# A change to a kernel

A Trainium2 kernel in raw Bass. Each change is traced through the code before it is run; then its result is given, and at the end why.

## The inputs

From the reference program:

~~~python
kernel_name = 'mk_perceiver_d2_seqx_r4_09e98b'
~~~

The reference program's inputs, by name, type and shape:

~~~text
x: float32 [8, 64, 256]
ctx_1024: float32 [8, 1024, 256]
fside_Bx16xSxS2_0: float32 [8, 16, 64, 1024]
L0_xattn_Wq: float32 [256, 256]
L0_xattn_Wk: float32 [256, 256]
L0_xattn_Wv: float32 [256, 256]
L0_xattn_Wo: float32 [256, 256]
L0_xattn_W1: float32 [1024, 256]
L0_xattn_b1: float32 [1024]
L0_xattn_W2: float32 [256, 1024]
L0_xattn_b2: float32 [256]
L0_xattn_g1: float32 [256]
L0_xattn_be1: float32 [256]
L0_xattn_g2: float32 [256]
L0_xattn_be2: float32 [256]
L0_attn_Ww: float32 [256, 256]
L0_attn_Wr: float32 [256, 256]
L0_attn_decay: float32 [4]
L0_attn_log_alpha: float32 [4]
L0_ffn_Wg: float32 [8, 256, 1024]
L0_ffn_Wu: float32 [8, 256, 1024]
L0_ffn_Wd: float32 [8, 1024, 256]
L1_xattn_Wq: float32 [256, 1024]
L1_xattn_Wkv: float32 [256, 2048]
L1_xattn_Wout: float32 [1024, 256]
L1_xattn_bout: float32 [256]
L1_attn_W_qkv: float32 [768, 256]
L1_attn_W_proj: float32 [256, 256]
L1_attn_b_proj: float32 [256]
L1_attn_ln_gamma: float32 [256]
L1_attn_ln_beta: float32 [256]
L1_attn_spatial_centers: float32 [256, 2]
L1_ffn_Wr: float32 [8, 256]
L1_ffn_br: float32 [8]
L1_ffn_W1: float32 [8, 1024, 256]
L1_ffn_b1: float32 [8, 1024]
L1_ffn_W2: float32 [8, 256, 1024]
L1_ffn_b2: float32 [8, 256]
~~~

## The kernel

This version passes the check below. Parts that the changes do not touch are left out, as marked.

~~~python
import numpy as np
import concourse.bass as bass
from concourse import mybir
from concourse.alu_op_type import AluOpType as ALU
F32 = mybir.dt.float32
F32R = mybir.dt.float32r
ACT = mybir.ActivationFunctionType
AX = mybir.AxisListType
P = 128
B, S, D = 8, 64, 256
TOK = B * S
NT = TOK // P
KC = D // P
KEYS = 1024
KT = KEYS // P
# ... lines 16 to 22 stand in the diff
XH, XD = 16, 64
GRP, GI = 8, 8
GM = KEYS // S
EPS = 1e-5
BIG = 1e30
def const_layout():
    p = np.arange(P)[:, None]
    c = np.arange(P)[None, :]
    c8 = np.arange(8)[None, :]
    i, j = np.arange(S)[None, :], p % S
    parts = {
# ... lines 34 to 36 left out
        "pick64": (p % 64 == np.arange(64)[None, :]),
        "half2": ((p % 32) // DK == np.arange(2)[None, :]),
        "group": np.where(p % GI == c % GI, 0.0, -BIG),
        "upper": i > j,
        "dist": np.where(i > j, i - j, 0),
        "low0": (j % 2 == 1) & (i == j - 1),
# ... lines 43 to 55 stand in the diff
        parts[f"up{k}"] = (i // (2 * s) == j // (2 * s)) & (i // s % 2 == 1) & (j // s % 2 == 0)
    at, where, cols = 0, {}, []
    for name, a in parts.items():
        a = np.asarray(a, np.float32)
        where[name] = (at, at + a.shape[1])
        at += a.shape[1]
# ... lines 62 to 66 left out
TILES = [("T", 4, 0), ("T", 4, 1), ("T", 5, 0), ("T", 5, 1), ("K", 2), ("T", 6, 1), ("T", 6, 0), ("T", 7, 1),
# ... lines 68 to 74 left out
    if tile[0] == "T" and tile[1] >= 4:
        return b - 1
    return b
class Chain:
    def __init__(self, eng, sem):
        self.eng, self.sem, self.base, self.n = eng, sem, 0, 0
    def add(self, ins):
        self.n += 1
        return ins.then_inc(self.sem, 1)
    def sync(self):
        self.eng.wait_ge(self.sem, self.base + self.n)
    def step(self, ins):
        self.add(ins)
        self.sync()
    def enter(self, i, per):
        self.before, self.per = self.base + self.n, per
        self.base, self.n = i * per + self.before, 0
    def leave(self, times):
        assert self.n == self.per, self.n
        self.base, self.n = self.before + times * self.per, 0
def perceiver(nc, A, out):
    sems = {}
    def sem(name):
        if name not in sems:
            sems[name] = nc.alloc_semaphore(name)
        return sems[name]
    def sb(name, *shape):
        return nc.alloc_sbuf_tensor(name, [P, *shape], F32)
# ... lines 103 to 117 stand in the diff
    PS = nc.alloc_psum_tensor("PS", [P, 8, 512], F32)
    def C(name):
        a, b = CONST_AT[name]
        return consts[:, a:b]
    class Carve:
        def __init__(self, at=0):
            self.at = at
        def __call__(self, *shape):
            n = int(np.prod(shape))
            v = arena[:, self.at:self.at + n]
            self.at += n
            assert self.at <= 36000, self.at
            if len(shape) == 1:
                return v
            names = "abcd"[:len(shape)]
            return v.rearrange(f"p ({' '.join(names)}) -> p {' '.join(names)}",
                               **{k: s for k, s in zip(names[1:], shape[1:])})
    def carve_r(carve, name, *shape):
        carve.at += -(arena_base // 4 + carve.at) % 8
        t = nc.alloc_sbuf_tensor_at(name, [P, *shape], F32R, offset=arena_base + 4 * carve.at)
        carve.at += int(np.prod(shape))
        assert carve.at <= 36000, carve.at
        return t
    def wide(ap):
        return ap.bitcast(F32)
    def bank(n, k=1):
        return PS[:, n:n + k, :].rearrange("p a b -> p (a b)")
    def bcast(ap, axis, shape):
        return ap.unsqueeze(axis).to_broadcast([ap.shape[0], *shape])
# ... lines 147 to 159 left out
    ca.at = after_w
# ... lines 161 to 179 left out
    MT, IT, T, TT, X = (cb(MH, NT, S) for _ in range(5))
# ... lines 181 to 195 left out
    after_wo1 = cd.at
    wq1, wkT1 = cd(KC, FF), cd(FC, D)
    hT_flat = hT[:].rearrange("p a b -> p (a b)")
# ... lines 199 to 201 left out
    after_ub = cd.at
    Ub0 = [Ub[:, 0], tmp_tok[:].rearrange("p a b -> p (a b)").rearrange("p (g n) -> p g n", g=GRP)]
    Z, PTx = cd(2, 4, P), cd(2, 4, P)
    qs1 = cd(2, TOK)
    mx1, rs1, ri1 = cd(2, 4), cd(2, 4), cd(2, 4)
# ... lines 207 to 245 stand in the diff
    def ln_dve(dve, ch, k, src, dst, signal=None):
        ch.sync()
        for t in range(NT):
# ... lines 249 to 259 left out
    def ln_act(act, k):
        act.wait_ge(sem("ln_var"), NT * k + 1)
        act.activation(std, mv[:, :, 1], ACT.Sqrt, bias=eps).then_inc(sem("ln_std"), 1)
# ... lines 263 to 270 left out
    def warm(pe, b, n):
        for _ in range(n):
            pe.matmul(PS[:, b, 0:D], C("ident"), consts[:, 0:D], start=True, stop=True)
    def tr_dve(dve, k, dst, b0=0, affine=None):
        dve.wait_ge(sem("tr_ps"), 2 * k - 1)
        if affine:
            dve.tensor_scalar(dst[:, 0], bank(b0), cols[:, 0:1], cols[:, 2:3], ALU.mult,
                              ALU.add).then_inc(sem("tr_sb"), 1)
        else:
            dve.tensor_copy(dst[:, 0], bank(b0)).then_inc(sem("tr_sb"), 1)
    def tr_act(act, k, dst, b0=0, affine=None):
        act.wait_ge(sem("tr_ps"), 2 * k)
        if affine:
            act.activation(dst[:, 1], bank(b0 + 1), ACT.Identity, scale=cols[:, 1:2],
                           bias=cols[:, 3:4]).then_inc(sem("tr_sb"), 1)
        else:
            act.copy(dst[:, 1], bank(b0 + 1)).then_inc(sem("tr_sb"), 1)
    def split_act(act, k, b0=0):
        act.wait_ge(sem("tr_ps"), 2 * k)
        for kc in range(KC):
            act.copy(xnT_h[:, kc], bank(b0 + kc)).then_inc(sem("tr_h"), 1)
    def split_dve(dve, n, b0=0):
        for kc in range(KC):
            dve.wait_ge(sem("tr_h"), 2 * n + kc - 1)
# ... lines 295 to 317 left out
    with nc.Block() as block:
        @block.sync
        def _(sp):
            sp.dma_start(x_tok[:], A["x"].rearrange("(t p) d -> p t d", p=P)).then_inc(sem("in_x"), 16)
            sp.dma_start(consts[:], A["consts"]).then_inc(sem("in_const"), 16)
            def w_in(dst, src, s):
                sp.dma_start(dst, src.rearrange("(k p) n -> p k n", p=P)).then_inc(sem(s), 16)
# ... lines 325 to 327 left out
            def context_in(b, first=False):
                if not first:
                    sp.wait_ge(sem("a_cl"), b * 2)
# ... lines 331 to 333 left out
            def bias_in(b, u, first=False):
                if not first:
                    for g in range(2):
                        sp.wait_ge(sem(f"a_tps{g}"), b * 8 + u - 7)
# ... lines 338 to 353 left out
            sp.wait_ge(sem("a_wkv"), 1)
            w_in(wo0, A["wo0"], "in_wo0")
            sp.wait_ge(sem("a_ot"), 2 * B + 1)
# ... lines 357 to 360 left out
            sp.wait_ge(sem("a2_o"), 2)
            with sp.Fori(0, NEXP // 2) as i:
                for e2 in range(2):
                    sp.wait_ge(sem("c_wl"), i * 16 + 8 * e2 + 8)
# ... lines 365 to 367 left out
            sp.wait_ge(sem("c_dn"), 4 + 8 * NEXP)
# ... lines 369 to 372 left out
            with sp.Fori(0, B // 2) as i:
                for j in range(2):
                    b = i * 2 + j
                    sp.wait_ge(sem("d_sim"), b * 2 + 1)
# ... lines 377 to 379 left out
                    sp.wait_ge(sem("d_w"), b * 4 + 1)
                    settle(sp)
                    sp.dma_start(ctxG[j], A["ctxG"][bass.ds(b, 1)].rearrange("a p g n -> p (a g) n"))\
                      .then_inc(sem(f"d_ctxG{j}"), 16)
            for dc in range(KC):
# ... lines 385 to 390 stand in the diff
            sp.wait_ge(sem("x_tok"), 6)
            sp.dma_start(out.rearrange("(t p) d -> p t d", p=P), x_tok[:]).then_inc(sem("stored"), 16)
            sp.wait_ge(sem("stored"), 16)
        @block.gpsimd
        def _(pool):
            def context(b, i, first=False):
# ... lines 397 to 400 left out
                for ki in range(KC):
                    pool.tensor_copy(ctx_h[i][:, ki], ctxT0[:, ki]).then_inc(sem("a_ch"), 1)
                context_low(b, i)
            def context_low(b, i):
                for ki in range(KC):
                    pool.wait_ge(sem("a_ch"), b * 2 + ki + 1)
# ... lines 407 to 425 left out
            pool.dma_start(cols[:], A["cols"]).then_inc(sem("in_vecs"), 16)
            pool.dma_start(vecs[:], A["vecs"].partition_broadcast(P)).then_inc(sem("in_vecs"), 16)
            def masked(name):
                return bcast(C(name), 1, (NT, S))
            for h in range(MH):
                pool.wait_ge(sem("b_t"), h + 1)
                pool.tensor_tensor(TT[:, h], MT[:, h], masked("up0"), ALU.mult).then_inc(sem("b_pool"), 1)
                pool.wait_ge(sem("b_pool"), 2 * h + 1)
                pool.tensor_tensor(TT[:, h], masked("pick64"), TT[:, h], ALU.subtract).then_inc(sem("b_pool"), 1)
# ... lines 435 to 442 left out
            pool.wait_ge(sem("d_ue0"), 2 * FC)
            def grouped(i, j):
# ... lines 445 to 447 left out
                pool.tensor_copy(Ub0[j].rearrange("p g (h i) -> p g h i", i=GI),
                                 U[:, 0, :, bass.ds(b * S, S)].rearrange("p h (g i) -> p g h i", i=GI))\
                    .then_inc(sem("d_ub0"), 1)
            pool.wait_ge(sem("d_ub0"), 1)
            grouped(0, 1)
            with pool.Fori(1, B // 2) as i:
# ... lines 454 to 460 stand in the diff
                        pool.wait_ge(sem("e_y"), 1)
                    else:
                        pool.wait_ge(sem("e_yown"), 4 * i + n)
                    pool.tensor_tensor(pair(y_tok, i), pair(y_tok, i), vec(v), ALU.mult if n == 0 else ALU.add)\
                        .then_inc(sem("e_yown"), 1)
                pool.wait_ge(sem("e_yown"), 4 * i + 3)
# ... lines 467 to 478 stand in the diff
            pe.sem_inc(sem("d_w"), 5)
            pe.sem_inc(sem("d_t"), 2)
            pe.sem_inc(sem("c_dn"), 4)
            pe.wait_ge(sem("in_const"), 16)
            tr_pe(pe, 1, xn_tok)
# ... lines 484 to 490 left out
            def tile_free(b, *tile, first=False, last_batch=False, tail=False):
                at, early = TILES.index(tile), False
                while True:
                    at -= 3
                    if at < 0:
                        if early:
                            return
                        at, early = at + len(TILES), True
# ... lines 499 to 546 left out
                n = tile_bank("T", u, g)
# ... lines 548 to 551 left out
            def weighted(b, kc):
                if kc == 0:
                    pe.wait_ge(sem("a_vev"), b * 4 + 4)
                for g in range(2):
                    pe.wait_ge(sem(f"a_tev{g}"), b * 8 + 4 * kc + 4)
                pe.wait_ge(sem("a_ot"), b * 2 + kc + 1)
# ... lines 558 to 643 left out
            halves = [slice(0, S), slice(S, P)]
# ... lines 645 to 707 left out
            def down(i, s, start=False, stop=False):
                pe.wait_ge(sem("c_hl"), i * 16 + s + 1)
                for t in range(NT):
                    tk = slice(t * P, (t + 1) * P)
                    last = mm3(pe, PS[:, 4 + t, 0:D], (h_h[:, s % 4, tk], h_l[:, s % 4, tk]),
                               (w_h[:, s % 4, 4 * P:], w_l[:, s % 4, 4 * P:]), start, stop)
                last.then_inc(sem("c_dn"), 1)
# ... lines 715 to 772 left out
            def sums(i, j):
# ... lines 774 to 780 left out
                for hf in range(2):
                    pe.wait_ge(sem("d_te"), b * 2 + hf + 1)
                    for dc in range(KC):
# ... lines 784 to 788 left out
                        last.then_inc(sem("d_w"), 1)
# ... lines 790 to 801 left out
            for c in range(FC):
# ... lines 803 to 809 left out
                last.then_inc(sem("d_o"), 1)
            pe.wait_ge(sem("d_oe"), FC)
            tok_mm(pe, hT, wo1, 2, sem("d_out"))
# ... lines 813 to 861 left out
            def weighted(t):
                def at(kc):
                    return kc * D + (t % 2) * P
                for kc in range(KC):
                    for j in range(4):
                        pe.matmul(PS[32 * j:32 * j + 32, 2 * (t // 2) + 1, at(kc):at(kc) + P], C("pair32"),
                                  PT[:, t, 2 * j + kc, :], start=True, stop=True)
                for kc in range(KC):
                    for b2 in range(2):
# ... lines 871 to 877 stand in the diff
            turned(1)
            turned(2)
# ... lines 880 to 888 left out
            for t in range(NT):
# ... lines 890 to 894 left out
                if t % 2:
                    last.then_inc(sem("e_out"), 1)
# ... lines 897 to 901 left out
            for t in range(NT):
                for ki in range(KC):
                    last = pe.matmul(PS[:, 2, t * NEXP:(t + 1) * NEXP], xnT[:, ki, t * P:(t + 1) * P],
                                     wrt[:, ki, :], start=ki == 0, stop=ki == KC - 1)
            last.then_inc(sem("f_log"), 1)
            warm(pe, 7, 4)
            pe.wait_ge(sem("f_oh8"), 1)
            counts = lambda a, b: PS[:, 4, a * NEXP:b * NEXP]
            chose = lambda a, b: oh8[:, a:b, :].rearrange("p t e -> p (t e)")
            pe.matmul(counts(0, NT + 1), zero8, C("column")[:, 0:(NT + 1) * NEXP], start=True, stop=False)
            pe.matmul(counts(0, NT), C("earlier"), chose(0, NT), start=False, stop=False)
            for back in range(1, NT + 1):
                last = pe.matmul(counts(back, NT + 1), C("ones"), chose(0, NT + 1 - back), start=False,
                                 stop=back == NT)
            last.then_inc(sem("f_count"), 1)
# ... lines 917 to 978 stand in the diff
            ln_act(act, 1)
            def context(ki):
                act.wait_ge(sem("a_ctx_in"), 16)
                act.copy(ctx_h[0][:, ki], ctxT0[:, ki]).then_inc(sem("a_ch"), 1)
            tr_act(act, 1, xnT)
            act.wait_ge(sem("in_wkv0"), 32)
            act.copy(wk_h[:], wk0).then_inc(sem("a_wkvh"), 1)
            act.copy(wv_h[:], wv0).then_inc(sem("a_wkvh"), 1)
            context(0)
            context(1)
            for mo in range(KC):
                act.wait_ge(sem("a_qps"), mo + 1)
                act.mul(qT0[:, mo], bank(2 + mo), DK ** -0.5).then_inc(sem("a_qsb"), 1)
            for mo in range(KC):
                act.wait_ge(sem("a_qsb"), mo + 1)
                act.copy(q_h[:, mo], qT0[:, mo]).then_inc(sem("a_qh"), 1)
# ... lines 995 to 1010 left out
                act.copy(pT[:, u % 4, 4:8, :].rearrange("p a b -> p (a b)"), bank(tile_bank("T", u, 1)))\
# ... lines 1012 to 1084 left out
            for k in range(1, LEVELS):
                for h in range(MH):
                    act.wait_ge(sem("b_x"), 4 * (k - 1) + h + 1)
                    act.copy(X[:, h].rearrange("p a b -> p (a b)"), PS[:, h, 0:NT * S]).then_inc(sem("b_xsb"), 1)
            for i in range(2):
                act.wait_ge(sem("b_vn"), i + 1)
                act.copy(two(vnew, i), bank(4 + i)).then_inc(sem("b_vnsb"), 1)
            tr_act(act, 5, aT)
            ln_act(act, 5)
            def weights(i, s):
# ... lines 1095 to 1097 left out
                act.copy(w_h[:, s % 4, :], stage[s // 8 % 2][:, s % 8, :]).then_inc(sem("c_wh"), 1)
            def experts(i, last_two=False):
                for s in range(16):
# ... lines 1101 to 1106 left out
                    act.copy(h_h[:, s % 4, :], hm[:, s % 2, :]).then_inc(sem("c_hh"), 1)
# ... lines 1108 to 1122 left out
            for c in range(FC):
                if c + 1 < FC:
                    queries(c + 1)
                for h2 in range(2):
                    act.wait_ge(sem("d_u1"), 2 * c + h2 + 1)
                    act.copy(U[:, 1, 2 * c + h2, :], bank(3 + 2 * h2)).then_inc(sem("d_ue1"), 1)
            act.wait_ge(sem("d_ue0"), 2 * FC)
# ... lines 1130 to 1138 left out
            def transposed(b):
                for hf in range(2):
                    act.wait_ge(sem("d_t"), b * 2 + hf + 3)
                    act.copy(PTx[:, hf].rearrange("p a b -> p (a b)"), bank(2 + hf)).then_inc(sem("d_te"), 1)
            def summed(b):
                for hf in range(2):
                    act.wait_ge(sem("d_w"), b * 4 + hf * 2 + 7)
# ... lines 1146 to 1155 left out
            for c in range(FC):
                act.wait_ge(sem("d_o"), c + 1)
                act.copy(hT[:, c, :], bank(c % 2)).then_inc(sem("d_oe"), 1)
# ... lines 1159 to 1163 left out
            act.mul(qTe[:, 0], bank(4), DK ** -0.5).then_inc(sem("e_qsb"), 1)
            act.wait_ge(sem("e_qk"), 3)
            act.mul(qTe[:, 1], bank(6), DK ** -0.5).then_inc(sem("e_qsb"), 1)
            act.wait_ge(sem("e_qk"), 4)
# ... lines 1168 to 1177 stand in the diff
                z = Ze[:, t].rearrange("p a b -> p (a b)")
                act.activation(z, z, ACT.Exp).then_inc(sem("e_e"), 1)
            def turned(t):
# ... lines 1181 to 1189 left out
            exps(3)
            turned(2)
            act.wait_ge(sem("e_t"), 7)
# ... lines 1193 to 1231 stand in the diff
            dve.sem_inc(sem("a_ot"), 1)
            dve.sem_inc(sem("d_z"), 2)
            dve.sem_inc(sem("d_we0"), 2)
# ... lines 1235 to 1240 left out
            ln_dve(dve, ch, 1, x_tok, xn_tok, sem("tr_src"))
            tr_dve(dve, 1, xnT)
            def key(b, n):
                c = slice((n % 2) * 512, (n % 2 + 1) * 512)
                dve.wait_ge(sem("a_kh"), b * 4 + n + 1)
                dve.tensor_tensor(kT_l[:, n // 2, c], bank(tile_bank("K", n)), wide(kT_h[:, n // 2, c]),
                                  ALU.subtract).then_inc(sem("a_kl"), 1)
# ... lines 1248 to 1252 left out
            def inverse(b, kc):
                dve.wait_ge(sem("a_exp"), b * 8 + 4 * kc + 4)
                ch.step(dve.reciprocal(rinv0, rsum0[:, 4 * kc:4 * kc + 4]))
                dve.tensor_tensor(rdiag, bcast(rinv0, 2, (4, 32)), bcast(C("pair32"), 1, (4, 32)),
                                  ALU.mult).then_inc(sem("a_rl"), 1)
            def outputs(b, kc):
                dve.wait_ge(sem("a_pv"), b * 2 + kc + 1)
# ... lines 1260 to 1280 left out
                dve.tensor_copy(pT[:, u % 4, 0:4, :].rearrange("p a b -> p (a b)"), bank(tile_bank("T", u, 0)))\
# ... lines 1282 to 1391 left out
            blocks = lambda b: PS[:, b, 0:NT * S].rearrange("p (t c) -> p t c", t=NT)
# ... lines 1393 to 1450 left out
            ln_dve(dve, ch, 6, x_tok, xn_tok, sem("tr_src"))
# ... lines 1452 to 1477 left out
            def summed(b):
                for hf in range(2):
                    dve.wait_ge(sem("d_w"), b * 4 + hf * 2 + 6)
# ... lines 1481 to 1484 left out
            dve.wait_ge(sem("d_ue1"), 2 * FC)
# ... lines 1486 to 1502 left out
            for i in range(2):
                dve.wait_ge(sem("d_out"), i + 1)
# ... lines 1505 to 1508 left out
            ln_dve(dve, ch, 7, x_tok, xn_tok, sem("tr_src"))
            tr_dve(dve, 8, xnT)
            ln_stats(dve, ch, xn_tok, range(NT))
            ln_dve(dve, ch, 8, xn_tok, y_tok).then_inc(sem("e_y"), 1)
# ... lines 1513 to 1522 stand in the diff
                    .rearrange("p j (c k) -> p j c k", k=S)
                m4 = mxe[:, t].rearrange("p (j c) -> p j c", j=4)
                dve.wait_ge(sem("e_s"), 2 * (t // 2) + 2)
                ch.step(dve.reduce_max(m4, s4, axis=AX.X))
                dve.tensor_tensor(Ze[:, t].rearrange("p (j c) k -> p j c k", j=4), s4, bcast(m4, 3, (4, 4, S)),
                                  ALU.subtract).then_inc(sem("e_z"), 1)
            def output(n):
# ... lines 1530 to 1533 left out
                dve.tensor_tensor(aT[:, :, tk], num, rie[:, :, tk], ALU.mult).then_inc(sem("e_a"), 1)
# ... lines 1535 to 1541 left out
            for i in range(2):
                dve.wait_ge(sem("e_out"), i + 1)
# ... lines 1544 to 1547 left out
            ln_dve(dve, ch, 9, x_tok, xn_tok, sem("tr_src"))
            tr_dve(dve, 9, xnT)
            dve.wait_ge(sem("f_log"), 1)
            router_b = bcast(vecs[:, V_RBR, 0:NEXP], 1, (NT, NEXP))
            ch.step(dve.tensor_tensor(logit, PS[:, 2, 0:NT * NEXP].rearrange("p (t e) -> p t e", t=NT), router_b,
                                      ALU.add))
            ch.step(dve.reduce_max(top, logit, axis=AX.X))
            ch.step(dve.tensor_tensor(eq8, logit, bcast(top, 2, (NT, NEXP)), ALU.is_equal))
# ... lines 1556 to 1619 stand in the diff
            ch.sync()
            dve.sem_inc(sem("x_tok"), 1)
def kernel(**inputs):
# ... lines 1623 to 1656 left out
    A, sent = {}, {}
    for k, v in arrays.items():
        v = np.ascontiguousarray(v)
        sent[f"in_{k}"] = v
        A[k] = nc.dram_tensor(f"in_{k}", v.shape, mybir.dt.from_np(v.dtype), kind="ExternalInput").ap()
# ... lines 1662 to 1665 left out
~~~

## The check

Each version is built for the chip and then run in the instruction-level simulator with its race detector on. The run must end, and the outputs must be finite and agree with the reference within bounds. A version can fail by a data race, a semaphore race, a deadlock, NaN or inf, wrong values, a read of memory that it has not written, or a refusal by the build. The simulator fills memory that was never written with NaN and refuses most reads of bytes that still belong to an earlier tile.

## Change 1, to the kernel above

~~~diff
--- before.py
+++ after.py
@@ -16,7 +16,9 @@
 H, DK = 16, 16
 FF, FC = 1024, 8
 NEXP = 8
-NB = NT + NEXP - 1
+BLK = 64
+OVER = TOK // BLK - 1
+PAIRS = NEXP // 2 + (OVER + 1) // 2
 ROW1 = KC * FF + FC * D + FC
 MH, MD = 4, 64
 LEVELS = 6
@@ -43,13 +45,14 @@
         "first": np.broadcast_to(8.0 - c8, (P, 8)),
         "ones": np.ones((P, P)),
         "earlier": (p < c),
-        "column": np.broadcast_to(c, (P, P)),
+        "column": np.broadcast_to(np.arange(2 * P), (P, 2 * P)),
         "row": p,
-        "full": np.broadcast_to(P * np.arange(NT), (P, NT)),
-        "before": np.broadcast_to((P * (c8.T > c8)).reshape(1, -1), (P, NEXP * NEXP)),
-        "upto": np.broadcast_to((P * (c8.T >= c8)).reshape(1, -1), (P, NEXP * NEXP)),
-        "block": np.broadcast_to(P * np.arange(NB), (P, NB)),
-        "slot": p + P * np.arange(NB),
+        "base": np.broadcast_to(BLK * c8, (P, NEXP)),
+        "full": np.broadcast_to(BLK * np.arange(1, OVER + 1), (P, OVER)),
+        "before": np.broadcast_to((BLK * (c8.T > c8)).reshape(1, -1), (P, NEXP * NEXP)),
+        "upto": np.broadcast_to((BLK * (c8.T >= c8)).reshape(1, -1), (P, NEXP * NEXP)),
+        "block": np.broadcast_to(BLK * np.arange(OVER), (P, OVER)),
+        "slot": np.where(np.arange(PAIRS) < PAIRS - 1, p + P * np.arange(PAIRS), p % BLK + P * np.arange(PAIRS)),
     }
     for k in range(LEVELS):
         s = 2 ** k
@@ -103,15 +106,20 @@
     consts = sb("consts", CONST.shape[1])
     x_tok = sb("x_tok", NT, D)
     xn_tok = sb("xn_tok", NT, D)
+    y_tok_at = nc.sbuf_base
     y_tok = sb("y_tok", NT, D)
+    tmp_tok_at = nc.sbuf_base
     tmp_tok = sb("tmp_tok", NT, D)
     xnT = sb("xnT", KC, TOK)
+    aT_at = nc.sbuf_base
     aT = sb("aT", KC, TOK)
     vecs = sb("vecs", NVEC, D)
     cols = sb("cols", 12 + 2 * MH)
     small = sb("small", 256)
     hT = sb("hT", FC, TOK)
+    xnT_h_at = nc.sbuf_base
     xnT_h = nc.alloc_sbuf_tensor("xnT_h", [P, KC, TOK], F32R)
+    xnT_l_at = nc.sbuf_base
     xnT_l = nc.alloc_sbuf_tensor("xnT_l", [P, KC, TOK], F32R)
     arena_base = nc.sbuf_base
     arena = sb("arena", 36000)
@@ -207,39 +215,47 @@
     ce = Carve()
     qTe = ce(KC, TOK)
     kz = ce(KC, 2, TOK)
-    Ze = ce(NT, H, S)
     PT = ce(NT, H // 2, P)
-    mxe, rie = ce(NT, H), ce(KC, TOK)
-    assert ce.at <= after_wo1
+    mxe = ce(NT, H)
+    Ze = hT_flat.rearrange("p (t h k) -> p t h k", t=NT, h=H)
+    rie = tmp_tok[:].rearrange("p a b -> p (a b)").rearrange("p (k n) -> p k n", k=KC)
+    after_e = ce.at
     ce = Carve(after_wo1)
     wqkv, wproj = ce(KC, 3 * D), ce(KC, D)
-    ce.at = after_wo1 + 2 * KC * FF
-    vpair = ce(B, H // 2, 2, DK)
-    assert ce.at <= after_ub
-    cf = Carve()
-    wblk = cf(3, ROW1)
-    wf1 = [wblk[:, j, 0:KC * FF].rearrange("p (k n) -> p k n", k=KC) for j in range(3)]
-    wf2 = [wblk[:, j, KC * FF:KC * FF + FC * D].rearrange("p (k n) -> p k n", k=FC) for j in range(3)]
-    bf1 = [wblk[:, j, KC * FF + FC * D:] for j in range(3)]
+    vpair = [nc.alloc_sbuf_tensor_at(f"vpair{n}", [P, B // 2, H // 2, 2, DK], F32, offset=at)
+             for n, at in enumerate((xnT_h_at, xnT_l_at))]
+    assert after_e + 3 * ROW1 <= after_wo1 and 36000 - 3 * ROW1 >= ce.at
+    homes = [36000 - (3 - n) * ROW1 for n in range(3)] + [after_e + n * ROW1 for n in range(3)]
+    homes += [0, 36000 - 4 * ROW1]
+    assert after_e + 3 * ROW1 <= homes[7]
+    wblk = [arena[:, at:at + ROW1] for at in homes]
+    wf1 = [w[:, 0:KC * FF].rearrange("p (k n) -> p k n", k=KC) for w in wblk]
+    wf2 = [w[:, KC * FF:KC * FF + FC * D].rearrange("p (k n) -> p k n", k=FC) for w in wblk]
+    bf1 = [w[:, KC * FF + FC * D:] for w in wblk]
+    cf = Carve(ROW1)
     wrt, b2f = cf(KC, NEXP), cf(D)
     logit, eq8, oh8 = cf(NT, NEXP), cf(NT, NEXP), cf(NT, NEXP)
     top = cf(NT)
-    ohT8 = cf(TOK)
-    over, blocks8 = cf(NEXP, NT), cf(NEXP)
+    over, blocks8 = cf(NEXP, OVER), cf(NEXP)
     ends3, ends, starts3, starts = cf(NEXP, NEXP), cf(NEXP), cf(NEXP, NEXP), cf(NEXP)
-    ended, owner, owner_row = cf(NB, NEXP), cf(NB), cf(NB)
-    place3, place = cf(NT, NEXP), cf(NT)
-    rel_place = cf(NB, NT)
+    ended, owner, owner_row = cf(OVER, NEXP), cf(OVER), cf(OVER)
+    rank3, rank, beyond = cf(NT, NEXP), cf(NT), cf(NT)
+    base3, base, start3, start = cf(NT, NEXP), cf(NT), cf(NT, NEXP), cf(NT)
+    first_place, place, rel_place = cf(NT), cf(NT), cf(3, NT)
     placed = cf(NT, P)
-    placeT = cf(TOK)
-    xg = cf(KC, P)
-    hb = cf(FC, P)
-    xn_h, xn_l = carve_r(cf, "xn_h", NT, D), carve_r(cf, "xn_l", NT, D)
-    pick = carve_r(cf, "pick", 3, NT, P)
-    pickT = carve_r(cf, "pickT", 3, TOK)
     yb_h, yb_l = carve_r(cf, "yb_h", D), carve_r(cf, "yb_l", D)
-    rows = nc.alloc_sbuf_tensor_at("rows", [P, NB], mybir.dt.int32, offset=arena_base + 4 * cf.at)
-    cf(NB)
+    rows = nc.alloc_sbuf_tensor_at("rows", [P, OVER], mybir.dt.int32, offset=arena_base + 4 * cf.at)
+    cf(OVER)
+    assert cf.at <= after_e
+    hb = hT_flat[:, 0:FC * P].rearrange("p (c n) -> p c n", c=FC)
+    xg = hT_flat[:, FC * P:FC * P + KC * 2 * P].rearrange("p (k n) -> p k n", k=KC)
+    ohT8, placeT = hT_flat[:, 2048:2048 + TOK], hT_flat[:, 2560:2560 + TOK]
+    def by_tile(ap):
+        return ap.rearrange("p a b -> p (a b)").rearrange("p (t d) -> p t d", t=NT)
+    xn_h, xn_l = by_tile(xnT_h[:]), by_tile(xnT_l[:])
+    pick = [nc.alloc_sbuf_tensor_at(f"pick{g}", [P, NT, 2 * P], F32R, offset=at)
+            for g, at in enumerate((y_tok_at, tmp_tok_at))]
+    pickT = nc.alloc_sbuf_tensor_at("pickT", [P, 2, TOK], F32R, offset=aT_at)
     def ln_stats(dve, ch, src, tiles):
         for t in tiles:
             ch.add(dve.bn_stats(stats[:, t, :], src[:, t, :]))
@@ -385,6 +401,19 @@
                 sp.wait_ge(sem(f"d_u{dc}"), 2 * FC)
             w_in(wqkv, A["wqkv"], "in_wqkv")
             w_in(wproj, A["wproj"], "in_wqkv")
+            def expert_in(e):
+                sp.dma_start(wblk[e], A["wf"][e * P:(e + 1) * P]).then_inc(sem(f"f_w{e // 2}"), 16)
+            sp.wait_ge(sem("d_w"), 4 * B + 5)
+            for e in (0, 1, 2):
+                expert_in(e)
+            sp.wait_ge(sem("d_o"), FC)
+            for e in (3, 4):
+                expert_in(e)
+            sp.wait_ge(sem("d_out"), 2)
+            expert_in(5)
+            sp.wait_ge(sem("e_out"), 2)
+            for e in (6, 7):
+                expert_in(e)
             sp.wait_ge(sem("x_tok"), 5)
             w_in(wrt, A["wrt"], "in_wrt")
             sp.dma_start(b2f[0:NEXP], A["b2f"]).then_inc(sem("in_wrt"), 16)
@@ -454,7 +483,8 @@
                 grouped(i, 0)
                 grouped(i, 1)
             pool.wait_ge(sem("d_w"), 4 * B + 5)
-            pool.memset(vpair, 0.0).then_inc(sem("e_set"), 1)
+            for n in range(2):
+                pool.memset(vpair[n][:], 0.0).then_inc(sem("e_set"), 1)
             for i in range(2):
                 for n, v in enumerate((V_LNG, V_LNB, V_BPROJ)):
                     if n == 0:
@@ -467,12 +497,11 @@
                 pool.tensor_tensor(pair(x_tok, i), pair(x_tok, i), pair(y_tok, i), ALU.add)\
                     .then_inc(sem("e_yown"), 1)
             pool.wait_ge(sem("f_rows"), 1)
-            for k in range(NB):
-                if k >= 3:
-                    pool.wait_ge(sem("f_dn"), k - 2)
-                pool.indirect_dma_start(wblk[:, k % 3, :], None, A["wf"],
-                                        bass.IndirectOffsetOnAxis(ap=rows[:, k:k + 1], axis=0))\
-                    .then_inc(sem(f"f_w{k % 3}"), 16)
+            for o in range(OVER):
+                pool.wait_ge(sem("f_dn"), o // 2 + 1)
+                pool.indirect_dma_start(wblk[o], None, A["wf"],
+                                        bass.IndirectOffsetOnAxis(ap=rows[:, o:o + 1], axis=0))\
+                    .then_inc(sem(f"f_w{o // 2}"), 16)
         @block.tensor
         def _(pe):
             pe.sem_inc(sem("d_sim"), 3)
@@ -871,7 +900,7 @@
                         b = 2 * t + b2
                         for j in range(4):
                             last = pe.matmul(PS[32 * j:32 * j + 32, 2 * (t // 2), at(kc) + b2 * S:at(kc) + (b2 + 1) * S],
-                                             vpair[:, b, 4 * kc + j].rearrange("p h d -> p (h d)"),
+                                             vpair[b // 4][:, b % 4, 4 * kc + j, :, :].rearrange("p h d -> p (h d)"),
                                              PT[:, t, 2 * j + kc, b2 * S:(b2 + 1) * S], start=True, stop=True)
                 last.then_inc(sem("e_o"), 1)
             turned(0)
@@ -917,62 +946,71 @@
             for t in range(NT):
                 last = pe.transpose(PS[0:NEXP, 3, t * P:(t + 1) * P], oh8[:, t, :], C("ident"))
             last.then_inc(sem("f_oht"), 1)
-            warm(pe, 7, 10)
-            def gather(k, j):
-                pe.wait_ge(sem("f_pick"), k + 1)
+            warm(pe, 7, 5)
+            def gather(g):
+                pe.wait_ge(sem("f_pick"), g + 1)
                 for kc in range(KC):
                     for t in range(NT):
                         for part in (xn_h, xn_l):
-                            last = pe.matmul(PS[:, 0, kc * P:(kc + 1) * P], part[:, t, kc * P:(kc + 1) * P],
-                                             pick[:, j, t, :], start=t == 0 and part is xn_h,
+                            last = pe.matmul(PS[:, 0, kc * 2 * P:(kc + 1) * 2 * P], part[:, t, kc * P:(kc + 1) * P],
+                                             pick[g % 2][:, t, :], start=t == 0 and part is xn_h,
                                              stop=t == NT - 1 and part is xn_l)
                 last.then_inc(sem("f_x"), 1)
-            def scatter(k, j, last_block=False):
-                pe.wait_ge(sem("f_yl"), k + 1)
-                pe.wait_ge(sem("f_pickT"), k + 1)
+            def scatter(p, last_pair=False):
+                pe.wait_ge(sem("f_yl"), p + 1)
+                pe.wait_ge(sem("f_pickT"), p + 1)
                 for t in range(NT):
                     for part in (yb_h, yb_l):
                         last = pe.matmul(PS[:, 6 + t // 2, (t % 2) * D:(t % 2 + 1) * D],
-                                         pickT[:, j, t * P:(t + 1) * P], part[:], start=False,
-                                         stop=last_block and t % 2 == 1 and part is yb_l)
+                                         pickT[:, p % 2, t * P:(t + 1) * P], part[:], start=False,
+                                         stop=last_pair and t % 2 == 1 and part is yb_l)
                 return last
-            def step(i, j, first=False, last_step=False):
-                k = i * 3 + j
-                pe.wait_ge(sem(f"f_w{j}"), i * 16 + 16)
-                pe.wait_ge(sem("f_xg"), k + 1)
+            def up(p, blocks):
+                pe.wait_ge(sem(f"f_w{p % 4}"), 32 if p < 4 else 32 + 16 * len(blocks))
+                pe.wait_ge(sem("f_xg"), p // 2 + 1)
                 for c in range(FC):
-                    for ki in range(KC):
-                        last = pe.matmul(PS[:, 1 + c // 4, (c % 4) * P:(c % 4 + 1) * P],
-                                         wf1[j][:, ki, c * P:(c + 1) * P], xg[:, ki, :],
-                                         start=ki == 0, stop=ki == KC - 1)
+                    for n, e in enumerate(blocks):
+                        tok = slice((p % 2) * P + n * BLK, (p % 2) * P + (n + 1) * BLK)
+                        at = n * 4 * BLK + (c % 4) * BLK
+                        for ki in range(KC):
+                            for r in halves:
+                                last = pe.matmul(PS[r, 1 + c // 4, at:at + BLK],
+                                                 wf1[e][:, ki, c * P + r.start:c * P + r.stop], xg[:, ki, tok],
+                                                 start=ki == 0, stop=ki == KC - 1)
                     if c % 4 == 3:
                         last.then_inc(sem("f_upd" if c // 4 else "f_upa"), 1)
-                if not first:
-                    scatter(k - 1, (j + 2) % 3)
-                if not last_step:
-                    gather(k + 1, (j + 1) % 3)
-                for c in range(FC):
-                    pe.wait_ge(sem("f_hd" if c // 4 else "f_ha"), k * 4 + c % 4 + 1)
-                    last = pe.matmul(PS[:, 5, 0:D], hb[:, c, :], wf2[j][:, c, :], start=c == 0, stop=c == FC - 1)
+            def down(p, blocks):
+                if len(blocks) == 2:
+                    for c in range(FC):
+                        pe.wait_ge(sem("f_hd" if c // 4 else "f_ha"), 8 * p + 2 * (c % 4) + 2)
+                        for n, e in enumerate(blocks):
+                            last = pe.matmul(PS[halves[n], 5, 0:D], hb[:, c, n * BLK:(n + 1) * BLK], wf2[e][:, c, :],
+                                             start=c == 0, stop=c == FC - 1)
+                else:
+                    for c in range(FC):
+                        pe.wait_ge(sem("f_hd" if c // 4 else "f_ha"), 8 * p + c % 4 + 1)
+                        last = pe.matmul(PS[halves[c % 2], 5, 0:D], hb[:, c, 0:BLK], wf2[blocks[0]][:, c, :],
+                                         start=c < 2, stop=c >= FC - 2)
                 last.then_inc(sem("f_dn"), 1)
             pe.wait_ge(sem("f_xnl"), 1)
-            gather(0, 0)
-            pe.wait_ge(sem("f_placed"), 1)
-            pe.matmul(bank(4), C("ones"), placed.rearrange("p a b -> p (a b)"), start=True, stop=True)\
-              .then_inc(sem("f_place"), 1)
+            gather(0)
             pe.wait_ge(sem("f_ohs"), 1)
             for t in range(NT):
                 pe.matmul(PS[:, 6 + t // 2, (t % 2) * D:(t % 2 + 1) * D], ohT8[0:NEXP, t * P:(t + 1) * P],
                           b2f[0:NEXP], start=t % 2 == 0, stop=False)
-            step(0, 0, first=True)
-            step(0, 1)
-            step(0, 2)
-            with pe.Fori(1, NB // 3) as i:
-                for j in range(3):
-                    step(i, j)
-            step(NB // 3, 0)
-            step(NB // 3, 1, last_step=True)
-            scatter(NB - 1, 1, last_block=True).then_inc(sem("f_done"), 1)
+            for p in range(PAIRS):
+                blocks = [e for e in (p % 4 * 2, p % 4 * 2 + 1) if p < 4 or e < OVER]
+                up(p, blocks)
+                if p == 0:
+                    pe.wait_ge(sem("f_placed"), 1)
+                    pe.matmul(bank(4), C("ones"), placed.rearrange("p a b -> p (a b)"), start=True, stop=True)\
+                      .then_inc(sem("f_place"), 1)
+                else:
+                    scatter(p - 1)
+                if p % 2 and p < PAIRS - 1:
+                    gather(p // 2 + 1)
+                down(p, blocks)
+            scatter(PAIRS - 1, last_pair=True).then_inc(sem("f_done"), 1)
         @block.scalar
         def _(act):
             act.sem_inc(sem("d_we1"), 2)
@@ -1168,10 +1206,10 @@
             for h2 in range(2):
                 last = act.activation(kz[:, 1, h2, :], bank(7), ACT.Copy, scale=half2[:, h2:h2 + 1])
             last.then_inc(sem("e_ksb"), 1)
-            act.wait_ge(sem("e_set"), 1)
+            act.wait_ge(sem("e_set"), 2)
             for n in range(2):
                 act.wait_ge(sem("e_v"), n + 1)
-                act.copy(vpair[0:S, 4 * n:4 * n + 4, :, 0, :],
+                act.copy(vpair[n][0:S, :, :, 0, :],
                          PS[0:S, n, :].rearrange("p (b g d) -> p b g d", b=4, d=DK)).then_inc(sem("e_vsb"), 1)
             def exps(t):
                 act.wait_ge(sem("e_z"), t + 1)
@@ -1193,39 +1231,29 @@
             act.copy(PT[:, 3, 0:4, :].rearrange("p a b -> p (a b)"), bank(6)).then_inc(sem("e_te3"), 1)
             ln_act(act, 9)
             tr_act(act, 9, xnT)
-            act.copy(xn_h[:].rearrange("p a b -> p (a b)"), xn_tok[:].rearrange("p a b -> p (a b)"))\
-               .then_inc(sem("f_xnh"), 1)
+            act.copy(xn_h, xn_tok[:]).then_inc(sem("f_xnh"), 1)
             act.wait_ge(sem("f_oht"), 1)
             act.copy(ohT8[0:NEXP], PS[0:NEXP, 3, :]).then_inc(sem("f_ohs"), 1)
-            def tokens(k):
-                act.wait_ge(sem("f_x"), k + 1)
-                act.copy(xg.rearrange("p a b -> p (a b)"), PS[:, 0, 0:KC * P]).then_inc(sem("f_xg"), 1)
-            def result(k):
-                act.wait_ge(sem("f_dn"), k + 1)
+            def tokens(g):
+                act.wait_ge(sem("f_x"), g + 1)
+                act.copy(xg.rearrange("p a b -> p (a b)"), bank(0)).then_inc(sem("f_xg"), 1)
+            tokens(0)
+            for p in range(PAIRS):
+                blocks = [e for e in (p % 4 * 2, p % 4 * 2 + 1) if p < 4 or e < OVER]
+                act.wait_ge(sem(f"f_w{p % 4}"), 32 if p < 4 else 32 + 16 * len(blocks))
+                act.wait_ge(sem("f_upa"), p + 1)
+                for c in range(4):
+                    for n, e in enumerate(blocks):
+                        at = n * 4 * BLK + c * BLK
+                        act.activation(hb[:, c, n * BLK:(n + 1) * BLK], PS[:, 1, at:at + BLK], ACT.Relu,
+                                       bias=bf1[e][:, c:c + 1]).then_inc(sem("f_ha"), 1)
+                if p == 0:
+                    act.wait_ge(sem("f_place"), 1)
+                    act.copy(placeT, bank(4)).then_inc(sem("f_placeT"), 1)
+                if p % 2 and p < PAIRS - 1:
+                    tokens(p // 2 + 1)
+                act.wait_ge(sem("f_dn"), p + 1)
                 act.copy(yb_h[:], PS[:, 5, 0:D]).then_inc(sem("f_yh"), 1)
-            def step(i, j, first=False, last_step=False):
-                k = i * 3 + j
-                if not first:
-                    result(k - 1)
-                act.wait_ge(sem(f"f_w{j}"), i * 16 + 16)
-                act.wait_ge(sem("f_upa"), k + 1)
-                for c in range(4):
-                    act.activation(hb[:, c, :], PS[:, 1, c * P:(c + 1) * P], ACT.Relu, bias=bf1[j][:, c:c + 1])\
-                       .then_inc(sem("f_ha"), 1)
-                if not last_step:
-                    tokens(k + 1)
-            tokens(0)
-            act.wait_ge(sem("f_place"), 1)
-            act.copy(placeT, bank(4)).then_inc(sem("f_placeT"), 1)
-            step(0, 0, first=True)
-            step(0, 1)
-            step(0, 2)
-            with act.Fori(1, NB // 3) as i:
-                for j in range(3):
-                    step(i, j)
-            step(NB // 3, 0)
-            step(NB // 3, 1, last_step=True)
-            result(NB - 1)
         @block.vector
         def _(dve):
             ch = Chain(dve, sem("dve_own"))
@@ -1513,10 +1541,10 @@
             dve.wait_ge(sem("e_qk"), 2)
             dve.tensor_tensor(kz[:, 0], bcast(bank(5), 1, (2, TOK)), bcast(C("half2"), 2, (2, TOK)),
                               ALU.mult).then_inc(sem("e_ksb"), 1)
-            dve.wait_ge(sem("e_set"), 1)
+            dve.wait_ge(sem("e_set"), 2)
             for n in range(2):
                 dve.wait_ge(sem("e_v"), n + 1)
-                dve.tensor_copy(vpair[S:P, 4 * n:4 * n + 4, :, 1, :],
+                dve.tensor_copy(vpair[n][S:P, :, :, 1, :],
                                 PS[S:P, n, :].rearrange("p (b g d) -> p b g d", b=4, d=DK)).then_inc(sem("e_vsb"), 1)
             def scores(t):
                 s4 = PS[:, 4 * (1 - t // 2):4 * (1 - t // 2) + 4, (t % 2) * D:(t % 2 + 1) * D]\
@@ -1556,64 +1584,63 @@
             ch.step(dve.tensor_tensor(eq8, eq8, bcast(C("first"), 1, (NT, NEXP)), ALU.mult))
             ch.step(dve.reduce_max(top, eq8, axis=AX.X))
             dve.tensor_tensor(oh8, eq8, bcast(top, 2, (NT, NEXP)), ALU.is_equal).then_inc(sem("f_oh8"), 1)
+            ch.step(dve.tensor_tensor(base3, oh8, bcast(C("base"), 1, (NT, NEXP)), ALU.mult))
+            ch.step(dve.reduce_sum(base, base3, axis=AX.X))
             dve.wait_ge(sem("f_xnh"), 1)
-            dve.tensor_tensor(xn_l[:], xn_tok[:], wide(xn_h[:]), ALU.subtract).then_inc(sem("f_xnl"), 1)
+            dve.tensor_tensor(xn_l, xn_tok[:], wide(xn_h), ALU.subtract).then_inc(sem("f_xnl"), 1)
             dve.wait_ge(sem("f_count"), 1)
-            ch.step(dve.tensor_tensor(over, bcast(PS[:, 4, NT * NEXP:(NT + 1) * NEXP], 2, (NEXP, NT)),
-                                      bcast(C("full"), 1, (NEXP, NT)), ALU.is_gt))
+            ch.step(dve.tensor_tensor(rank3, PS[:, 4, 0:NT * NEXP].rearrange("p (t e) -> p t e", t=NT), oh8, ALU.mult))
+            ch.step(dve.reduce_sum(rank, rank3, axis=AX.X))
+            ch.step(dve.tensor_scalar(beyond, rank, float(BLK), None, ALU.is_ge))
+            ch.step(dve.tensor_tensor(first_place, rank, base, ALU.add))
+            ch.step(dve.scalar_tensor_tensor(rel_place[:, 0], beyond, 4096.0, first_place, ALU.mult, ALU.add))
+            def picks(g, at):
+                dve.tensor_tensor(pick[g % 2][:], bcast(C("column"), 1, (NT, 2 * P)), bcast(at, 2, (NT, 2 * P)),
+                                  ALU.is_equal).then_inc(sem("f_pick"), 1)
+            picks(0, rel_place[:, 0])
+            ch.step(dve.tensor_scalar_add(rel_place[:, 1], rel_place[:, 0], -2.0 * P))
+            picks(1, rel_place[:, 1])
+            ch.step(dve.tensor_tensor(over, bcast(PS[:, 4, NT * NEXP:(NT + 1) * NEXP], 2, (NEXP, OVER)),
+                                      bcast(C("full"), 1, (NEXP, OVER)), ALU.is_gt))
             ch.step(dve.reduce_sum(blocks8, over, axis=AX.X))
             square = lambda ap: ap.rearrange("p (a b) -> p a b", a=NEXP)
             ch.add(dve.tensor_tensor(ends3, bcast(blocks8, 1, (NEXP, NEXP)), square(C("upto")), ALU.mult))
             ch.step(dve.tensor_tensor(starts3, bcast(blocks8, 1, (NEXP, NEXP)), square(C("before")), ALU.mult))
             ch.add(dve.reduce_sum(ends, ends3, axis=AX.X))
             ch.step(dve.reduce_sum(starts, starts3, axis=AX.X))
-            ch.step(dve.tensor_tensor(ended, bcast(ends, 1, (NB, NEXP)), bcast(C("block"), 2, (NB, NEXP)), ALU.is_le))
+            ch.step(dve.tensor_tensor(start3, oh8, bcast(starts, 1, (NT, NEXP)), ALU.mult))
+            ch.step(dve.reduce_sum(start, start3, axis=AX.X))
+            ch.step(dve.scalar_tensor_tensor(start, start, float(BLK * NEXP - BLK), base, ALU.add, ALU.subtract))
+            ch.step(dve.tensor_tensor(start, start, beyond, ALU.mult))
+            ch.step(dve.tensor_tensor(place, first_place, start, ALU.add))
+            dve.tensor_tensor(placed, bcast(C("ident"), 1, (NT, P)), bcast(place, 2, (NT, P)), ALU.mult)\
+               .then_inc(sem("f_placed"), 1)
+            ch.step(dve.tensor_tensor(ended, bcast(ends, 1, (OVER, NEXP)), bcast(C("block"), 2, (OVER, NEXP)),
+                                      ALU.is_le))
             ch.step(dve.reduce_sum(owner, ended, axis=AX.X))
             ch.step(dve.tensor_scalar(owner, owner, float(NEXP - 1), float(P), ALU.min, ALU.mult))
             ch.step(dve.tensor_scalar(owner_row, owner, C("row")[:, 0:1], None, ALU.add))
             dve.tensor_copy(rows[:], owner_row).then_inc(sem("f_rows"), 1)
-            ch.step(dve.tensor_tensor(place3, PS[:, 4, 0:NT * NEXP].rearrange("p (t e) -> p t e", t=NT),
-                                      bcast(starts, 1, (NT, NEXP)), ALU.add))
-            ch.step(dve.tensor_tensor(place3, place3, oh8, ALU.mult))
-            ch.step(dve.reduce_sum(place, place3, axis=AX.X))
-            ch.step(dve.tensor_tensor(rel_place, bcast(place, 1, (NB, NT)), bcast(C("block"), 2, (NB, NT)),
-                                      ALU.subtract))
-            def picks(k, j):
-                dve.tensor_tensor(pick[:, j], bcast(C("column"), 1, (NT, P)),
-                                  bcast(rel_place[:, bass.ds(k, 1), :].rearrange("p a t -> p (a t)"), 2, (NT, P)),
-                                  ALU.is_equal).then_inc(sem("f_pick"), 1)
-            def picksT(k, j):
-                dve.tensor_tensor(pickT[:, j, :], placeT, C("slot")[:, bass.ds(k, 1)].to_broadcast([P, TOK]),
+            ch.add(dve.tensor_scalar_add(rel_place[:, 1], place, -float(BLK * NEXP)))
+            ch.step(dve.tensor_scalar_add(rel_place[:, 2], place, -float(BLK * NEXP) - 2.0 * P))
+            for p in range(PAIRS):
+                blocks = [e for e in (p % 4 * 2, p % 4 * 2 + 1) if p < 4 or e < OVER]
+                dve.wait_ge(sem(f"f_w{p % 4}"), 32 if p < 4 else 32 + 16 * len(blocks))
+                dve.wait_ge(sem("f_upd"), p + 1)
+                for c in range(4, FC):
+                    for n, e in enumerate(blocks):
+                        at = n * 4 * BLK + (c - 4) * BLK
+                        dve.tensor_scalar(hb[:, c, n * BLK:(n + 1) * BLK], PS[:, 2, at:at + BLK],
+                                          bf1[e][:, c:c + 1], 0.0, ALU.add, ALU.max).then_inc(sem("f_hd"), 1)
+                if p == 0:
+                    dve.wait_ge(sem("f_placeT"), 1)
+                dve.tensor_tensor(pickT[:, p % 2, :], placeT, C("slot")[:, p:p + 1].to_broadcast([P, TOK]),
                                   ALU.is_equal).then_inc(sem("f_pickT"), 1)
-            def result(k):
-                dve.wait_ge(sem("f_yh"), k + 1)
+                if p in (1, 3):
+                    dve.wait_ge(sem("f_x"), p // 2 + 1)
+                    picks(2 + p // 2, rel_place[:, 1 + p // 2])
+                dve.wait_ge(sem("f_yh"), p + 1)
                 dve.tensor_tensor(yb_l[:], PS[:, 5, 0:D], wide(yb_h[:]), ALU.subtract).then_inc(sem("f_yl"), 1)
-            def step(i, j, first=False, last_steps=False):
-                k = i * 3 + j
-                if not first:
-                    result(k - 1)
-                dve.wait_ge(sem(f"f_w{j}"), i * 16 + 16)
-                dve.wait_ge(sem("f_upd"), k + 1)
-                for c in range(4):
-                    dve.tensor_scalar(hb[:, 4 + c, :], PS[:, 2, c * P:(c + 1) * P], bf1[j][:, 4 + c:5 + c], 0.0,
-                                      ALU.add, ALU.max).then_inc(sem("f_hd"), 1)
-                if not last_steps:
-                    picks(k + 2, (j + 2) % 3)
-                picksT(k, j)
-            picks(0, 0)
-            dve.tensor_tensor(placed, bcast(C("ident"), 1, (NT, P)), bcast(place, 2, (NT, P)), ALU.mult)\
-               .then_inc(sem("f_placed"), 1)
-            picks(1, 1)
-            dve.wait_ge(sem("f_placeT"), 1)
-            step(0, 0, first=True)
-            step(0, 1)
-            step(0, 2)
-            with dve.Fori(1, NB // 3) as i:
-                for j in range(3):
-                    step(i, j)
-            step(NB // 3, 0, last_steps=True)
-            step(NB // 3, 1, last_steps=True)
-            result(NB - 1)
             dve.wait_ge(sem("f_done"), 1)
             for i in range(2):
                 ch.add(dve.tensor_tensor(two(x_tok, i), bank(6 + i), two(x_tok, i), ALU.add))
~~~

### Trace

1. Hunks in order.
 - Constants: `BLK = 64`, so `OVER = 512 // 64 - 1 = 7` and `PAIRS = 4 + 4 = 8`.
 - Constant table: `column` is 256 wide; `base` is new; `full`, `block` and `slot` are resized.
 - Addresses: `y_tok_at`, `tmp_tok_at`, `aT_at`, `xnT_h_at`, `xnT_l_at` are recorded.
 - Carving: `Ze`, `hb`, `xg`, `ohT8`, `placeT` move into `hT`; `rie` into `tmp_tok`; `vpair` into `xnT_h`/`xnT_l`; `pick` into `y_tok`/`tmp_tok`; `pickT` into `aT`; eight `wblk` homes.
 - Sync queue: eight expert loads on `f_w0..3`.
 - Pool: two `vpair` memsets and seven indirect loads.
 - PE: new `gather`, `scatter`, `up`, `down` over banks 0, 1, 2, 5, 6, 7.
 - ScalarE: unrolled pair loop, `e_set` at 2.
 - VectorE: `e_set` at 2, the base/rank/place arithmetic, unrolled pair loop.

2. Homes. `ROW1 = 2048 + 2048 + 8 = 4104`. The new `ce` holds 1024 + 2048 + 4096 + 64 = 7232 = `after_e`. Homes are 23688, 27792, 31896, 7232, 11336, 15440, 0, 19584. The third low home ends at 19544, below 19584. `cf` starts at 4104 and needs under 2000 floats, so `cf.at <= after_e` holds. Home 7 overlaps `wqkv`/`wproj` and home 6 overlaps `qTe`, `kz` and part of `PT`; both load after `sp.wait_ge(sem("e_out"), 2)`, when PE has issued and finished the projection. Homes 0 to 5 depend on carve lines left out; the waits on `d_w`, `d_o` and `d_out` name the last PE readers of that phase. Nothing printed contradicts them.

3. SBUF growth: constants go from 547 to 679 floats in the printed tail, 528 bytes per partition. `NVEC` and three constant entries are not printed, so a total cannot be formed.

4. `f_w` counts. For p < 4 each semaphore receives two loads, 32. Overflow loads o = 0..5 add 32 each to `f_w0..2`, and o = 6 adds 16 to `f_w3`. Waits are 32, then 64, 64, 64, 48. Could the overflow load hit weights in use? `pool.wait_ge(sem("f_dn"), o // 2 + 1)` follows `down(o // 2)`, which itself waited for all `f_ha` and `f_hd` increments, so the biases are read too. The DMA skill page wants the full multiple of 16 for completion; each wait is for the full sum of what can be in flight.

5. PSUM in `up`. For each c, n: ki = 0 starts both halves, ki = 1 adds. The halves lie in different quadrants, and the Trainium skill's PSUM page makes groups in different quadrants independent. Offsets are n·256 + (c%4)·64, at most 448 + 64 = 512. ScalarE reads bank 1 after `f_upa`, VectorE bank 2 after `f_upd`. The next `up` follows `down`, whose waits reach 8p + 8 for two blocks and 8·7 + 4 = 60 for the last; the producers give 8 per pair and 4 at p = 7. These agree.

6. `down` and `scatter`. Bank 5 is rewritten by `down(p)` only after `scatter(p-1)` waited `f_yl >= p`, which follows both readers. For p = 7 even c go to the low half and odd c to the high half, and `slot` repeats `p % BLK` there, so the scatter adds the two halves. `pickT[p % 2]` is reused after `scatter(p-2)`, which precedes `up(p)` and so `f_upd`.

7. `pick` and `xg`. `picks(0)` and `picks(1)` run up front; `picks(2)` at p = 1 waits `f_x >= 1`, `picks(3)` at p = 3 waits `f_x >= 2`. Gathers 1, 2, 3 follow `up(1)`, `up(3)`, `up(5)`. `tokens` rewrites `xg` after the gather that follows the last `up` reading it. No cycle: the VectorE picks needed at p = 3 are issued at p = 1.

8. Arithmetic. A token with rank < 64 gets 64e + rank. Beyond it, `start + 448 - base` plus `base + rank` gives rank + starts + 448, at least 512. Subtracting 512 or 768 puts it in the windows of gathers 2 and 3. The 4096 offset keeps overflow tokens out of gathers 0 and 1. At most 511 // 64 = 7 overflow blocks exist. The values are right if each operand is read after it lands.

9. That condition needs each VectorE neighbour checked. The unchanged line is `dve.tensor_tensor(oh8, eq8, bcast(top, 2, (NT, NEXP)), ALU.is_equal).then_inc(sem("f_oh8"), 1)`. It bumps `f_oh8` only, and is not passed to `ch.add`. The added next instruction is `ch.step(dve.tensor_tensor(base3, oh8, bcast(C("base"), 1, (NT, NEXP)), ALU.mult))`.
 Does anything order this read of `oh8` after the write? `step` is `add` then `sync`: the wait comes after the `base3` instruction. The last wait before it belongs to `reduce_max(top, eq8)`, which precedes the `oh8` write. VectorE does not wait on `f_oh8` between them.

10. Formerly the same spot had `dve.wait_ge(sem("f_xnh"), 1)`, the `xn_l` subtraction, then `dve.wait_ge(sem("f_count"), 1)`. `f_count` is raised by PE after `pe.wait_ge(sem("f_oh8"), 1)`, so later VectorE reads of `oh8` were ordered through PE. `rank3` still has that cover; `base3` sits ahead of it.

11. Could queue order on VectorE serve instead? The Trainium skill's VectorE page says the DRAIN does not make a same-engine read-after-write safe and that a semaphore is needed; it measured stale reads of a just-written tile. So the 32 floats of `oh8` are read by `base3` with no order to their write.

12. Other VectorE neighbours: `base`, `rank`, `beyond`, `first_place`, `rel_place[:, 0]` each follow a `ch.step`. The rewrite of `rel_place[:, 1]` after `picks(1, ...)` has many waits on later VectorE results in between. `placed` follows the step of `place`. `rows` follows the step of `owner_row`. These close.

13. Weighing: layout, counters and arithmetic hold on the printed lines. One fault stands: the unordered write and read of `oh8`, present on every schedule because both instructions are adjacent on one queue with no wait. With the race detector on, the expected first report is a data race between the `oh8` write and the `base3` read, ahead of any wrong value in `base`.

Verdict before the run: it fails with a data race (chance of passing: 5 in 100).

### Result

The version failed with a data race.

~~~text
RaceCondition: Single-core race (core 0)
READ(arena) without proper synchronization with prior op WRITE(arena) which is DVE instruction #1072, but this READ is only synchronized with DVE instructions through #1071.
Prior Instruction I-7559 : DVE TensorTensor wait:S[dve_own]>=186 out=[dt.float32@arena_set+4440:[[36000, 128], [1, 32]]] in=[dt.float32@arena_set+4408:[[36000, 128], [1, 32]], dt.float32@arena_set+4472:[[36000, 128], [1, 4], [0, 8]]] op=AluOpType.is_equal  update:S[f_oh8]++1
Current Instruction I-7560 : DVE TensorTensor out=[dt.float32@arena_set+4794:[[36000, 128], [1, 32]]] in=[dt.float32@arena_set+4440:[[36000, 128], [1, 32]], dt.float32@consts_set+1075:[[1617, 128], [0, 4], [1, 8]]] op=AluOpType.mult  update:S[dve_own]++1
~~~

## Trying a fix

Step 9 found it: I-7559 (#1072) writes `oh8` at `arena_set+4440` and raises only `f_oh8`; I-7560 reads those 32 floats into `base3` at +4794, covered only through #1071. VectorE needs a wait on `f_oh8` between them.

~~~diff
--- before.py
+++ after.py
@@ -1585,4 +1585,5 @@
             ch.step(dve.reduce_max(top, eq8, axis=AX.X))
             dve.tensor_tensor(oh8, eq8, bcast(top, 2, (NT, NEXP)), ALU.is_equal).then_inc(sem("f_oh8"), 1)
+            dve.wait_ge(sem("f_oh8"), 1)
             ch.step(dve.tensor_tensor(base3, oh8, bcast(C("base"), 1, (NT, NEXP)), ALU.mult))
             ch.step(dve.reduce_sum(base, base3, axis=AX.X))
~~~

The `oh8` write raises `f_oh8` once on completion, so a VectorE wait for 1 orders the `base3` read after it. PE keeps its own wait for 1, the `ch` counts stay as they are, and no memory is added. The write precedes the wait, so no cycle forms. The remaining risk is a second fault the report hid: the homes and reused tiles rest partly on left-out lines, while the printed pair loops close. Chance of passing: 80 in 100.

The patched version stopped with an error in the simulator.

~~~text
RuntimeError: Attempt to update semaphore #139 f_w0 in software dma but it must start at 0 and instead its value is 32
~~~

### A second try, on top of the first

The first try's cause was right: the data race is gone, and a fault that it hid now shows. The message says that semaphore 139, `f_w0`, stands at 32 when a software DMA updates it, and must start at 0. `expert_in` brings the 32: `e // 2` is 0 for experts 0 and 1, two sync-queue loads of 16. Pool's `indirect_dma_start` then raises the same `f_w{o // 2}`, which the change set off: before it, Pool alone raised these. `f_w1` to `f_w3` carry the same slip. A repair has to give each semaphore one kind of DMA. Four further names would do that, but the build has too few semaphores left. So the eight static loads move to Pool, behind the same waits, and every count stays.

~~~diff
--- before.py
+++ after.py
@@ -402,17 +402,4 @@
             w_in(wqkv, A["wqkv"], "in_wqkv")
             w_in(wproj, A["wproj"], "in_wqkv")
-            def expert_in(e):
-                sp.dma_start(wblk[e], A["wf"][e * P:(e + 1) * P]).then_inc(sem(f"f_w{e // 2}"), 16)
-            sp.wait_ge(sem("d_w"), 4 * B + 5)
-            for e in (0, 1, 2):
-                expert_in(e)
-            sp.wait_ge(sem("d_o"), FC)
-            for e in (3, 4):
-                expert_in(e)
-            sp.wait_ge(sem("d_out"), 2)
-            expert_in(5)
-            sp.wait_ge(sem("e_out"), 2)
-            for e in (6, 7):
-                expert_in(e)
             sp.wait_ge(sem("x_tok"), 5)
             w_in(wrt, A["wrt"], "in_wrt")
@@ -486,4 +473,13 @@
             for n in range(2):
                 pool.memset(vpair[n][:], 0.0).then_inc(sem("e_set"), 1)
+            def expert_in(e):
+                pool.dma_start(wblk[e], A["wf"][e * P:(e + 1) * P]).then_inc(sem(f"f_w{e // 2}"), 16)
+            for e in (0, 1, 2):
+                expert_in(e)
+            pool.wait_ge(sem("d_o"), FC)
+            for e in (3, 4):
+                expert_in(e)
+            pool.wait_ge(sem("d_out"), 2)
+            expert_in(5)
             for i in range(2):
                 for n, v in enumerate((V_LNG, V_LNB, V_BPROJ)):
@@ -497,4 +493,7 @@
                 pool.tensor_tensor(pair(x_tok, i), pair(x_tok, i), pair(y_tok, i), ALU.add)\
                     .then_inc(sem("e_yown"), 1)
+            pool.wait_ge(sem("e_out"), 2)
+            for e in (6, 7):
+                expert_in(e)
             pool.wait_ge(sem("f_rows"), 1)
             for o in range(OVER):
~~~

Only Pool's DMAs now raise `f_w0` to `f_w3`, from 0, as `in_vecs` and the old expert loads did. No semaphore and no byte is added. The `vpair` memsets stay ahead of the loads, and the wait on `e_out` follows Pool's `y_tok` work, so no cycle shows. New risks are orders that only the sync queue's earlier waits gave, and a further hidden fault in the homes or the overflow pairs, not yet reached. Chance of passing: 77 in 100.

The patched version passed the check.

The run confirms both repairs together in the simulator; the patched version was not run on a chip. The patch cures both faults. It gives up the sync queue for the eight static loads, and experts 6 and 7 now also wait behind Pool's `y_tok` and `x_tok` work. "VectorE needs a wait on `f_oh8`" is too narrow: `base3` could also move behind the `f_count` wait. "Pool alone raised these" holds for `f_w0` to `f_w2`; `f_w3` is new. "A repair has to give each semaphore one kind of DMA" asks for more than the message does: it requires only the value 0 where a software DMA starts on the semaphore. No printed line shows "too few semaphores left".

## Why change 1 failed

Two rules decide. The first is the race message's, and the Trainium skill's VectorE page agrees: a VectorE read of bytes that the previous VectorE instruction wrote is not made safe by queue order; it needs a wait or an explicit drain between them. In the passing kernel VectorE next touched `oh8` after the `f_count` wait, which PE serves after its own wait on `f_oh8`.

The second comes from the simulator's error: a semaphore that a software DMA raises must start at 0 there. Before the change the expert loads' semaphores had only Pool's increments, from the first load on. The change put sync-queue loads first on the same names, so correct totals did not help.

A chip would be exposed to the race too: the VectorE page measured stale reads between adjacent VectorE instructions on trn2 despite the DRAIN. How many of these 32 values would be stale was not run.

The trace in hindsight. Steps 9 to 11 decided the first failure, and they hold: the `oh8` write, the `base3` read, the late wait inside `step` and the lost cover through `f_count`.

Recounted and holding: the homes 23688 to 19584, the constants 547 and 679, the waits 8p + 8 and 60, and the overflow places from 512 up to block seven.

Step 4 counted the shared `f_w` semaphores rightly but did not ask which queue raised each first, and there lay the second fault. Step 13's "One fault stands" is false, since the runs showed two, and its "counters" hold only as totals.

Step 2 rested on left-out carve lines for homes 0 to 5, and step 3 left its space total open. The build went through, which settles step 3. The patched version passed with homes 0 to 5 unchanged, with their loads on Pool behind the same named waits.

To carry over. When a VectorE instruction is inserted right after one whose result it reads, find a wait before it that can be met only once the producer has completed, be it on the producer's own semaphore or through another engine. A helper that waits after issuing, or a cover that comes only after the new reader, is too late. When loads are split between the sync queue and Pool, check who raises each semaphore first as well as its total: one that Pool's DMAs raise must still be at 0 when the first of those DMAs uses it.
